# Filler matmuls on TensorE ahead of the last tile's gram, in a layer-1 PSUM bank

A Trainium2 kernel in raw Bass, reviewed for correctness before it was run.

## The reference

~~~python
import numpy as np
import jax
import jax.numpy as jnp
def _softmax(x, axis=-1):
    return jax.nn.softmax(x, axis=axis)
def _gelu(x):
    return jax.nn.gelu(x, approximate=True)
def _silu(x):
    return jax.nn.silu(x)
def _sigmoid(x):
    return jax.nn.sigmoid(x)
def _layernorm(x, axis=-1, eps=1e-05):
    m = jnp.mean(x, axis=axis, keepdims=True)
    v = jnp.var(x, axis=axis, keepdims=True)
    return (x - m) / jnp.sqrt(v + eps)
def _scatter_add(tgt, idx, src, axis=0):
    return tgt.at[idx].add(src)
def _segment_sum(src, seg, n):
    return jax.ops.segment_sum(src, seg, n)
kernel_name = 'mk_dlrm_tower_d1_rec_r8_547c8e'
def setup_inputs(seed: int=0):
    np.random.seed(seed)
    _w = jnp.asarray
    def _rec_inputs():
        import jax
        import jax.numpy as jnp
        _tk = jax.random.key(seed)
        ids = jnp.stack([jax.random.randint(jax.random.fold_in(_tk, 200 + f), (512,), 0, v, jnp.int32) for f, v in enumerate([125000, 1000, 1000, 12500, 1000, 12500, 12500, 12500, 1250, 12500, 12500, 12500, 1250, 1250, 12500, 1250, 1000, 1000, 1000, 1250, 1000, 1000, 1250, 1250, 1000, 1000])], axis=1)
        tbl_0 = 0.05 * jax.random.normal(jax.random.fold_in(_tk, 500 + 0), (125000, 128), jnp.float32)
        tbl_1 = 0.05 * jax.random.normal(jax.random.fold_in(_tk, 500 + 1), (1000, 128), jnp.float32)
        tbl_2 = 0.05 * jax.random.normal(jax.random.fold_in(_tk, 500 + 2), (1000, 128), jnp.float32)
        tbl_3 = 0.05 * jax.random.normal(jax.random.fold_in(_tk, 500 + 3), (12500, 128), jnp.float32)
        tbl_4 = 0.05 * jax.random.normal(jax.random.fold_in(_tk, 500 + 4), (1000, 128), jnp.float32)
        tbl_5 = 0.05 * jax.random.normal(jax.random.fold_in(_tk, 500 + 5), (12500, 128), jnp.float32)
        tbl_6 = 0.05 * jax.random.normal(jax.random.fold_in(_tk, 500 + 6), (12500, 128), jnp.float32)
        tbl_7 = 0.05 * jax.random.normal(jax.random.fold_in(_tk, 500 + 7), (12500, 128), jnp.float32)
        tbl_8 = 0.05 * jax.random.normal(jax.random.fold_in(_tk, 500 + 8), (1250, 128), jnp.float32)
        tbl_9 = 0.05 * jax.random.normal(jax.random.fold_in(_tk, 500 + 9), (12500, 128), jnp.float32)
        tbl_10 = 0.05 * jax.random.normal(jax.random.fold_in(_tk, 500 + 10), (12500, 128), jnp.float32)
        tbl_11 = 0.05 * jax.random.normal(jax.random.fold_in(_tk, 500 + 11), (12500, 128), jnp.float32)
        tbl_12 = 0.05 * jax.random.normal(jax.random.fold_in(_tk, 500 + 12), (1250, 128), jnp.float32)
        tbl_13 = 0.05 * jax.random.normal(jax.random.fold_in(_tk, 500 + 13), (1250, 128), jnp.float32)
        tbl_14 = 0.05 * jax.random.normal(jax.random.fold_in(_tk, 500 + 14), (12500, 128), jnp.float32)
        tbl_15 = 0.05 * jax.random.normal(jax.random.fold_in(_tk, 500 + 15), (1250, 128), jnp.float32)
        tbl_16 = 0.05 * jax.random.normal(jax.random.fold_in(_tk, 500 + 16), (1000, 128), jnp.float32)
        tbl_17 = 0.05 * jax.random.normal(jax.random.fold_in(_tk, 500 + 17), (1000, 128), jnp.float32)
        tbl_18 = 0.05 * jax.random.normal(jax.random.fold_in(_tk, 500 + 18), (1000, 128), jnp.float32)
        tbl_19 = 0.05 * jax.random.normal(jax.random.fold_in(_tk, 500 + 19), (1250, 128), jnp.float32)
        tbl_20 = 0.05 * jax.random.normal(jax.random.fold_in(_tk, 500 + 20), (1000, 128), jnp.float32)
        tbl_21 = 0.05 * jax.random.normal(jax.random.fold_in(_tk, 500 + 21), (1000, 128), jnp.float32)
        tbl_22 = 0.05 * jax.random.normal(jax.random.fold_in(_tk, 500 + 22), (1250, 128), jnp.float32)
        tbl_23 = 0.05 * jax.random.normal(jax.random.fold_in(_tk, 500 + 23), (1250, 128), jnp.float32)
        tbl_24 = 0.05 * jax.random.normal(jax.random.fold_in(_tk, 500 + 24), (1000, 128), jnp.float32)
        tbl_25 = 0.05 * jax.random.normal(jax.random.fold_in(_tk, 500 + 25), (1000, 128), jnp.float32)
        _rk = jax.random.fold_in(_tk, 7)
        r_bottom_output = -0.000520686 + 1.00062 * jax.random.normal(jax.random.fold_in(_rk, 101), (512, 128), jnp.float32)
        W_top1 = 0.0456912 * jax.random.normal(jax.random.fold_in(_tk, 801), (479, 512), jnp.float32)
        W_top2 = 0.0441942 * jax.random.normal(jax.random.fold_in(_tk, 802), (512, 256), jnp.float32)
        W_top3 = 0.0625 * jax.random.normal(jax.random.fold_in(_tk, 803), (256, 1), jnp.float32)
        b_top1 = jnp.zeros((512,), jnp.float32)
        b_top2 = jnp.zeros((256,), jnp.float32)
        return (r_bottom_output, ids, tbl_0, tbl_1, tbl_2, tbl_3, tbl_4, tbl_5, tbl_6, tbl_7, tbl_8, tbl_9, tbl_10, tbl_11, tbl_12, tbl_13, tbl_14, tbl_15, tbl_16, tbl_17, tbl_18, tbl_19, tbl_20, tbl_21, tbl_22, tbl_23, tbl_24, tbl_25, W_top1, b_top1, W_top2, b_top2, W_top3)
    r_bottom_output, ids, tbl_0, tbl_1, tbl_2, tbl_3, tbl_4, tbl_5, tbl_6, tbl_7, tbl_8, tbl_9, tbl_10, tbl_11, tbl_12, tbl_13, tbl_14, tbl_15, tbl_16, tbl_17, tbl_18, tbl_19, tbl_20, tbl_21, tbl_22, tbl_23, tbl_24, tbl_25, W_top1, b_top1, W_top2, b_top2, W_top3 = _rec_inputs()
    def _L0_rec_setup():
        import jax, jax.numpy as jnp
        import numpy as np
        NUM_FEATURES = 27
        _TRIU_I, _TRIU_J = np.triu_indices(NUM_FEATURES, k=1)
        key = jax.random.key(seed)
        k1, k2 = jax.random.split(key)
        bottom_output = jax.random.normal(k1, (2048, 128), dtype=jnp.float32)
        embeddings = jax.random.normal(k2, (2048, 26, 128), dtype=jnp.float32)
        return {'bottom_output': bottom_output, 'embeddings': embeddings}
    _L0_rec_all = _L0_rec_setup()
    _L0_rec_in = {k: v for k, v in _L0_rec_all.items() if k in ()}
    del _L0_rec_all
    return {'r_bottom_output': r_bottom_output, 'ids': ids, 'tbl_0': tbl_0, 'tbl_1': tbl_1, 'tbl_2': tbl_2, 'tbl_3': tbl_3, 'tbl_4': tbl_4, 'tbl_5': tbl_5, 'tbl_6': tbl_6, 'tbl_7': tbl_7, 'tbl_8': tbl_8, 'tbl_9': tbl_9, 'tbl_10': tbl_10, 'tbl_11': tbl_11, 'tbl_12': tbl_12, 'tbl_13': tbl_13, 'tbl_14': tbl_14, 'tbl_15': tbl_15, 'tbl_16': tbl_16, 'tbl_17': tbl_17, 'tbl_18': tbl_18, 'tbl_19': tbl_19, 'tbl_20': tbl_20, 'tbl_21': tbl_21, 'tbl_22': tbl_22, 'tbl_23': tbl_23, 'tbl_24': tbl_24, 'tbl_25': tbl_25, 'W_top1': W_top1, 'b_top1': b_top1, 'W_top2': W_top2, 'b_top2': b_top2, 'W_top3': W_top3}
def reference(r_bottom_output, ids, tbl_0, tbl_1, tbl_2, tbl_3, tbl_4, tbl_5, tbl_6, tbl_7, tbl_8, tbl_9, tbl_10, tbl_11, tbl_12, tbl_13, tbl_14, tbl_15, tbl_16, tbl_17, tbl_18, tbl_19, tbl_20, tbl_21, tbl_22, tbl_23, tbl_24, tbl_25, W_top1, b_top1, W_top2, b_top2, W_top3):
    import jax
    import jax.numpy as jnp
    def _L0_rec_ref(bottom_output, embeddings):
        import jax, jax.numpy as jnp
        import numpy as np
        NUM_FEATURES = 27
        _TRIU_I, _TRIU_J = np.triu_indices(NUM_FEATURES, k=1)
        all_emb = jnp.concatenate([bottom_output[:, None, :], embeddings], axis=1)
        gram = jnp.einsum('bfd,bgd->bfg', all_emb, all_emb)
        return gram[:, _TRIU_I, _TRIU_J]
    e = jnp.stack([tbl_0[ids[:, 0]], tbl_1[ids[:, 1]], tbl_2[ids[:, 2]], tbl_3[ids[:, 3]], tbl_4[ids[:, 4]], tbl_5[ids[:, 5]], tbl_6[ids[:, 6]], tbl_7[ids[:, 7]], tbl_8[ids[:, 8]], tbl_9[ids[:, 9]], tbl_10[ids[:, 10]], tbl_11[ids[:, 11]], tbl_12[ids[:, 12]], tbl_13[ids[:, 13]], tbl_14[ids[:, 14]], tbl_15[ids[:, 15]], tbl_16[ids[:, 16]], tbl_17[ids[:, 17]], tbl_18[ids[:, 18]], tbl_19[ids[:, 19]], tbl_20[ids[:, 20]], tbl_21[ids[:, 21]], tbl_22[ids[:, 22]], tbl_23[ids[:, 23]], tbl_24[ids[:, 24]], tbl_25[ids[:, 25]]], axis=1)
    z = _L0_rec_ref(r_bottom_output, e)
    z = z.reshape(z.shape[0], -1)
    h = jnp.concatenate([z, r_bottom_output], axis=1)
    h = jnp.maximum(h @ W_top1 + b_top1, 0.0)
    h = jnp.maximum(h @ W_top2 + b_top2, 0.0)
    y = h @ W_top3
    return y
_drawn_inputs = setup_inputs
def setup_inputs(seed=0):
    import zlib
    import numpy as np
    out = dict(_drawn_inputs(seed))
    spreads = {'b_top1': (0.0, 0.1), 'b_top2': (0.0, 0.1)}
    factors = {}
    for name, (base, spread) in spreads.items():
        noise = np.random.default_rng([zlib.crc32(name.encode()), seed]).standard_normal(out[name].shape)
        drawn = base * np.exp(spread * noise) if base else spread * noise
        out[name] = jnp.asarray(drawn.astype(out[name].dtype))
    for name, factor in factors.items():
        out[name] = (out[name] * factor).astype(out[name].dtype)
    return out
~~~

## The kernel before

This version passed the check below.

~~~python
from contextlib import ExitStack
import concourse.bass as bass
from concourse import mybir
F32 = mybir.dt.float32
F32R = mybir.dt.float32r
I32 = mybir.dt.int32
I16 = mybir.dt.int16
ALU = mybir.AluOpType
ACT = mybir.ActivationFunctionType
B = 512
D = 128
TABLES = 26
NF = TABLES + 1
LANES = 128
TILES = B // LANES
Q = 4
QP = 32
FP = 28
U = LANES // Q
LOOKED_UP = [1, 2, 4, 8, 16, 17, 18, 20, 21, 24, 25]
LONG = [8]
NL = len(LOOKED_UP)
GATHERED = [i for i in range(TABLES) if i not in LOOKED_UP]
NG = len(GATHERED)
SLOTS = [i + 1 for i in GATHERED + LOOKED_UP] + [0]
GROUP = 4
GROUPS = [range(a, min(a + GROUP, NG)) for a in range(0, NG, GROUP)]
TURNS = len(GROUPS)
KP = 128
RUNS = (7, 9)
REST = (1000 - KP * RUNS[0], 1250 - KP * RUNS[1])
KCS = tuple(n + 1 for n in RUNS)
MAX_KC = max(KCS)
MAX_HALF = MAX_KC // 2
DELTAS = NF // 2
WRAP = NF - 1
ZG = 9
ZC = NF // ZG
ZK = ZG * DELTAS
H1, H2 = 512, 256
M1 = H1 // 128
UNIT = 16
UNITS = U // UNIT
STEPS = 8
STEP = U // STEPS
BANKS = 2
GPS = 2
TOP_FROM = 3
TOP = 3
LOOK = 4
WARM_UP = 3
WARM_ON = 2
OH_RING = 4
HL_RING = 2
RAW_RING = 4
FIRST = 4
FAR_RING = 3
def slot_of(j):
    return NG + j
def chunks(j):
    return KCS[1] if LOOKED_UP[j] in LONG else KCS[0]
def base_column(j):
    return 1 if LOOKED_UP[j] in LONG else 0
def looks(first, end, behind):
    order = []
    for j in range(first, end):
        if j + 1 < NL:
            order.append(("compare", j + 1, 0))
        order.append(("look", j, 0))
        if j in behind:
            order.append(("turn", *behind[j]))
    return order
def pairs(t):
    return [("pairs", t, c) for c in range(ZC)]
def l1(t, first=0):
    return [("l1", t, part) for part in range(first, 2 * ZC)]
def gram(t, first=0, end=STEPS):
    return [("gram", t, part) for part in range(first, end)]
BEHIND = {1: (0, 0), 2: (0, 1), 3: (0, 2), 4: (0, 3), 6: (1, 0), 7: (1, 1), 8: (1, 2), 9: (1, 3)}
AHEAD = [("compare", 0, 0)] + looks(0, NL - 7, BEHIND)
def last_l1():
    order = [("pairs", 3, 0), ("l2", 3, 0), ("l1", 3, 0), ("pairs", 3, 1), ("l1", 3, 1), ("pairs", 3, 2)]
    return order + l1(3, 2) + [("l2", 3, 1)]
def layer1(t, among, behind):
    return [("pairs", t, 0), ("pairs", t, 1), *among, ("l1", t, 0), ("l1", t, 1), ("pairs", t, 2), *behind, *l1(t, 2)]
GRAMS = [(looks(NL - 7, NL - 6, BEHIND), [("bottom", 0, 0), *gram(0, 0, 3)]),
         (looks(NL - 6, NL - 5, BEHIND), gram(0, 3, 6)),
         (looks(NL - 5, NL - 4, BEHIND), [*gram(0, 6, 8), *gram(1, 0, 1)]),
         (looks(NL - 4, NL - 3, BEHIND), [("bottom", 0, 1), *gram(1, 1, 4)]),
         (looks(NL - 3, NL - 2, BEHIND), [*gram(1, 4, 7), ("turn", 2, 0)]),
         (looks(NL - 2, NL - 1, BEHIND), [*gram(1, 7, 8), *layer1(0, [("bottom", 1, 0)], [("turn", 2, 1), ("turn", 2, 2)]), ("bottom", 1, 1)]),
         (looks(NL - 1, NL, BEHIND), [*layer1(1, [("bottom", 2, 0)], [("turn", 2, 3)]), *gram(2, 0, 2)])]
BETWEEN = [("l2", 0, 1), *gram(2, 2, 4), ("bottom", 2, 1), *gram(2, 4, 6), ("l2", 1, 1), *gram(2, 6, 8)]
LAST_GRAM = [([("turn", 3, 0), ("turn", 3, 1)], [("turn", 3, 3), *gram(3, 0, 3)]),
              (layer1(2, [("bottom", 3, 0)], [])[0:5], gram(3, 3, 6)),
              ([*layer1(2, [], [])[4:], ("turn", 3, 2)], gram(3, 6, 8))]
AFTER = [("l2", 2, 1), ("bottom", 3, 1), *last_l1()]
def in_rounds(segments):
    return [s for first, _ in segments for s in first] + [s for _, second in segments for s in second]
ORDER = AHEAD + in_rounds(GRAMS) + BETWEEN + in_rounds(LAST_GRAM) + AFTER
USES = [s for s in ORDER if s[0] in ("turn", "pairs")]
def bank(step, i, part=0):
    return USES.index((step, i, part)) % BANKS
def gram_bank(t, unit):
    return (UNITS * t + unit) % GPS
def top_bank(n):
    return TOP_FROM + (n + 1) % TOP
def look_bank(j):
    return j % LOOK
def spread_bank(j):
    return LOOK + j if j < 2 else look_bank(j)
def paired(j):
    return j % 2 == 1
def chunk_rows(j, c):
    return REST[base_column(j)] if c == chunks(j) - 1 else KP
def by_act(j):
    return LOOKED_UP[j] in LONG or paired(j) and j < NL - 1
def act_made(j):
    return sum(by_act(i) for i in range(j + 1))
def turn_count(t, g):
    return TURNS * t + g + 1
def tower(nc, bottom, ids, ids_t, ids_16, tables, w1, b1, w2, b2, w3, out):
    ctx = ExitStack()
    with ctx:
        def sb(name, shape, dt=F32):
            return ctx.enter_context(nc.sbuf_tensor(name, shape, dt))
        def sem(name):
            return ctx.enter_context(nc.semaphore(name))
        with (nc.sbuf_tensor("ids_b", [128, NL - FIRST, B], I16) as ids_b, nc.sbuf_tensor("far", [KP, FAR_RING, B], F32) as far,
              nc.sbuf_tensor("away", [KP, B], F32) as away, nc.sbuf_tensor("idt_h", [NL, B], I16) as idt_h,
              nc.sbuf_tensor("idt_i", [NL, B], I32) as idt_i, nc.sbuf_tensor("idt", [128, B], F32R) as idt,
              nc.sbuf_tensor("pick", [128, FIRST], F32R) as pick):
            pass
        gram = sb("gram", [128, 2, NF, U])
        pairs = sb("pairs", [128, NF - 1 + DELTAS, QP])
        zt = sb("zt", [ZK, 2, ZC, LANES])
        h1 = sb("h1", [128, 2, M1, LANES])
        z = sb("z", [128, NF * DELTAS])
        h2 = sb("h2", [128, H2])
        h2w = sb("h2w", [128, H2])
        y_col = sb("y_col", [LANES, TILES, QP])
        y_row = sb("y_row", [LANES, TILES, QP])
        ids_sb = sb("ids_sb", [128, TILES * TABLES], I32)
        bot = sb("bot", [128, B])
        rows = sb("rows", [128, TILES, NG, D])
        emb = sb("emb", [128, TILES, LANES, FP])
        raw = sb("raw", [KP, RAW_RING, MAX_KC * D])
        hi = sb("hi", [KP, HL_RING, MAX_KC * D], F32R)
        lo = sb("lo", [KP, HL_RING, MAX_KC * D], F32R)
        onehot = sb("onehot", [KP, OH_RING, MAX_HALF, B], F32R)
        row_i = sb("row_i", [KP, 2 * len(RUNS)], I32)
        scrap = sb("scrap", [KP, 1])
        row_f = sb("row_f", [KP, 2 * len(RUNS)])
        ident = sb("ident", [128, 128])
        w1z = sb("w1z", [ZK, ZC, H1])
        w1b = sb("w1b", [128, H1])
        w2_sb = sb("w2_sb", [128, M1, H2])
        w3_b = sb("w3_b", [128, H2])
        b1_sb = sb("b1_sb", [128, M1])
        b2_b = sb("b2_b", [128, H2])
        ring = ctx.enter_context(nc.psum_tensor("ring", [128, BANKS, 512], F32))
        acc = ctx.enter_context(nc.psum_tensor("acc", [128, TOP_FROM + TOP, 512], F32))
        ids_in = sem("ids_in")
        bot_in = sem("bot_in")
        w_in = sem("w_in")
        w1b_in = sem("w1b_in")
        first_raw_in = sem("first_raw_in")
        raw_in = [sem(f"raw_in{k}") for k in range(RAW_RING)]
        rows_in = [[sem(f"rows_in{t}_{g}") for g in range(TURNS)] for t in range(TILES)]
        out_done = sem("out_done")
        ident_set = sem("ident_set")
        ones_set = sem("ones_set")
        row_set = sem("row_set")
        row_ready = sem("row_ready")
        raw_clear = sem("raw_clear")
        hi_ready = sem("hi_ready")
        lo_ready = sem("lo_ready")
        idb_in = [sem(f"idb_in{k}") for k in range((NL - FIRST + 1) // 2)]
        idt_in = sem("idt_in")
        idt_zero = sem("idt_zero")
        idt_ready = sem("idt_ready")
        idt_stored = sem("idt_stored")
        pick_ready = sem("pick_ready")
        first_ready = sem("first_ready")
        ids_spread = sem("ids_spread")
        far_ready = sem("far_ready")
        away_ready = sem("away_ready")
        oh_dve = sem("oh_dve")
        oh_act = sem("oh_act")
        oh_used = sem("oh_used")
        emb_last = sem("emb_last")
        turned = sem("turned")
        emb_look = sem("emb_look")
        emb_bot = sem("emb_bot")
        emb_turned = sem("emb_turned")
        gram_done = sem("gram_done")
        cut_act = sem("cut_act")
        cut_dve = sem("cut_dve")
        pairs_ready = sem("pairs_ready")
        z_ready = sem("z_ready")
        pairs_done = sem("pairs_done")
        zt_ready = sem("zt_ready")
        l1_done = sem("l1_done")
        h1_ready = sem("h1_ready")
        l2_done = sem("l2_done")
        h2_ready = sem("h2_ready")
        y_zero = sem("y_zero")
        y_summed = sem("y_summed")
        y_ready = sem("y_ready")
        def l2_out(t):
            b = GPS if t < TILES - 1 else top_bank(2 * t - 1)
            return acc[:, b, 0:H2]
        block = ctx.enter_context(nc.Block())
        @block.sync
        def _(sp):
            def load_runs(j, c0, c1, landed):
                n = chunks(j) - 1
                table = tables[LOOKED_UP[j]][0:KP * n, :].rearrange("(p k) d -> p (k d)", k=n)
                sp.dma_start(raw[:, j % RAW_RING, c0 * D:c1 * D], table[:, c0 * D:c1 * D]).then_inc(landed, 16)
            def load_rest(j, landed):
                n = chunks(j) - 1
                sp.dma_start(raw[0:chunk_rows(j, n), j % RAW_RING, n * D:(n + 1) * D],
                             tables[LOOKED_UP[j]][KP * n:, :]).then_inc(landed, 16)
            def load_rows(j):
                load_runs(j, 0, chunks(j) - 1, raw_in[j % RAW_RING])
                load_rest(j, raw_in[j % RAW_RING])
            def load_ids(k):
                first, end = 2 * k, min(2 * k + 2, NL - FIRST)
                sp.dma_start(ids_b[:, first:end, :].rearrange("p j b -> p (j b)"),
                             ids_16[FIRST + first:FIRST + end, :].rearrange("j b -> (j b)").unsqueeze(0)
                             .broadcast_to([128, (end - first) * B])).then_inc(idb_in[k], 16)
            sp.dma_start(idt_i[:], ids_t).then_inc(idt_in, 16)
            load_runs(0, 0, chunks(0) // 2, first_raw_in)
            load_runs(0, chunks(0) // 2, chunks(0) - 1, raw_in[0])
            sp.wait_ge(raw_clear, RAW_RING)
            load_rest(0, raw_in[0])
            load_rest(1, raw_in[1])
            load_rows(2)
            load_rows(3)
            sp.wait_ge(idt_stored, 16)
            load_ids(0)
            for j in range(RAW_RING, NL):
                sp.wait_ge(lo_ready, 2 * (j - RAW_RING + 1))
                load_rows(j)
                if j % 2 and (j - 3) // 2 < len(idb_in):
                    load_ids((j - 3) // 2)
                if j == RAW_RING:
                    sp.dma_start(bot[:], bottom).then_inc(bot_in, 16)
            sp.wait_ge(oh_used, 2 * (NL - 2))
            sp.dma_start(w1b[:], w1[ZC * ZK:, :]).then_inc(w1b_in, 16)
            sp.dma_start(w1z[:], w1[0:ZC * ZK, :].rearrange("(c k) n -> k c n", c=ZC)).then_inc(w_in, 16)
            sp.dma_start(w2_sb[:], w2.rearrange("(c k) n -> k c n", c=M1)).then_inc(w_in, 16)
            sp.dma_start(w3_b[:], w3.broadcast_to([128, H2])).then_inc(w_in, 16)
            sp.dma_start(b1_sb[:], b1).then_inc(w_in, 16)
            sp.dma_start(b2_b[:], b2.broadcast_to([128, H2])).then_inc(w_in, 16)
            for t in range(TILES):
                sp.wait_ge(y_ready, t + 1)
                sp.dma_start(out[t * LANES:(t + 1) * LANES, :].rearrange("(q u) o -> q (u o)", q=Q),
                             y_row[0:LANES:QP, t, :]).then_inc(out_done, 16)
            sp.wait_ge(out_done, 16 * TILES)
        @block.gpsimd
        def _(pool):
            for a, n in enumerate(RUNS):
                nc.gpsimd.iota(row_i[:, a:a + 1], pattern=[[1, 1]], base=0, channel_multiplier=-n).then_inc(row_set, 1)
                b = len(RUNS) + a
                nc.gpsimd.iota(row_i[:, b:b + 1], pattern=[[1, 1]], base=KP * n, channel_multiplier=1 - n
                               ).then_inc(row_set, 1)
            pool.wait_ge(ones_set, 1)
            nc.gpsimd.affine_select(out=ident[:], in_=ident[:], compare_op=ALU.is_equal, fill=0.0, base=0,
                                    pattern=[[-1, 128]], channel_multiplier=1).then_inc(ident_set, 1)
            pool.wait_ge(ids_in, 16)
            for t in range(TILES):
                for g, slots in enumerate(GROUPS):
                    for slot in slots:
                        table = GATHERED[slot]
                        col = t * TABLES + table
                        nc.gpsimd.indirect_dma_start(
                            out=rows[:, t, slot, :], out_offset=None, in_=tables[table],
                            in_offset=bass.IndirectOffsetOnAxis(ap=ids_sb[:, col:col + 1], axis=0),
                        ).then_inc(rows_in[t][g], 16)
        @block.scalar
        def _(act):
            def split(j, half=0):
                if j >= HL_RING:
                    act.wait_ge(oh_used, 2 * (j - HL_RING + 1))
                if j == 0:
                    each = chunks(0) // 2 * D
                    act.wait_ge(raw_in[0] if half else first_raw_in, 32 if half else 16)
                    part = slice(half * each, (half + 1) * each)
                    nc.scalar.copy(hi[:, 0, part], raw[:, 0, part]).then_inc(hi_ready, 1)
                    return
                act.wait_ge(raw_in[j % RAW_RING], 32 * (j // RAW_RING + 1))
                nc.scalar.copy(hi[:, j % HL_RING, 0:chunks(j) * D], raw[:, j % RAW_RING, 0:chunks(j) * D]
                               ).then_inc(hi_ready, 2)
            def difference(j):
                if j < FIRST:
                    act.wait_ge(ids_spread, j + 1)
                    of = acc[0:KP, spread_bank(j), :]
                else:
                    act.wait_ge(idb_in[(j - FIRST) // 2], 16)
                    of = ids_b[0:KP, j - FIRST, :]
                if j >= FAR_RING:
                    act.wait_ge(oh_dve, 2 * (j - FAR_RING + 1))
                c = base_column(j)
                nc.scalar.activation(far[:, j % FAR_RING, :], of, ACT.Identity,
                                     bias=row_f[:, c:c + 1]).then_inc(far_ready, 1)
            act.dma_start(ids_sb[:], ids).then_inc(ids_in, 16)
            n = chunks(1) - 1
            act.dma_start(raw[:, 1, 0:n * D], tables[LOOKED_UP[1]][0:KP * n, :].rearrange("(p k) d -> p (k d)", k=n)
                          ).then_inc(raw_in[1], 16)
            act.wait_ge(row_ready, 1)
            nc.scalar.activation(scrap[:], row_f[:, 0:1], ACT.Abs)
            for step, t, part in ORDER:
                if step == "compare":
                    if t == 0:
                        difference(0)
                        act.wait_ge(idt_ready, 1)
                        act.dma_start(ids_16, idt_h[:]).then_inc(idt_stored, 16)
                        split(0, 0)
                        difference(1)
                        split(0, 1)
                    elif t < HL_RING:
                        split(t)
                    if by_act(t):
                        if act_made(t) > 1:
                            act.wait_ge(oh_act, act_made(t) - 1)
                        act.wait_ge(far_ready, t + 1)
                        nc.scalar.activation(away[:], far[:, t % FAR_RING, :], ACT.Abs).then_inc(away_ready, 1)
                        act.wait_ge(away_ready, act_made(t))
                        n = 2 * t
                        if n >= OH_RING:
                            act.wait_ge(oh_used, n - OH_RING + 1)
                        nc.scalar.activation(onehot[:, n % OH_RING, 0, :], away[:], ACT.Relu,
                                             bias=1.0, scale=-1.0).then_inc(oh_act, 1)
                    if 0 < t < NL - 1:
                        difference(t + 1)
                elif step == "look":
                    if t + HL_RING < NL:
                        split(t + HL_RING)
                    if t == NL - 1:
                        n = 2 if paired(t) else 1
                        first, b = slot_of(t + 1 - n), look_bank(t + 1 - n)
                        act.wait_ge(oh_used, 2 * (t + 1))
                        for a, e in ((0, 1), (1, TILES)):
                            nc.scalar.copy(emb[:, a:e, :, first:first + n],
                                           acc[:, b:b + n, a * LANES:e * LANES].rearrange("d j (t p) -> d t p j", p=LANES)
                                           ).then_inc(emb_last, 1)
                    elif paired(t):
                        first, b = slot_of(t - 1), look_bank(t - 1)
                        act.wait_ge(oh_used, 2 * (t + 1))
                        nc.scalar.copy(emb[:, :, :, first:first + 2],
                                       acc[:, b:b + 2, :].rearrange("d j (t p) -> d t p j", t=TILES)
                                       ).then_inc(emb_look, 2)
                    if t == RAW_RING + 2:
                        act.wait_ge(bot_in, 16)
                        nc.scalar.copy(emb[:, :, :, NF - 1].rearrange("d t (u q) -> d t q u", q=Q),
                                       bot[:].rearrange("d (t q u) -> d t q u", t=TILES, q=Q)).then_inc(emb_bot, 1)
                elif step == "turn":
                    act.wait_ge(turned, turn_count(t, part))
                    b = bank(step, t, part)
                    slots = GROUPS[part]
                    n = len(slots)
                    nc.scalar.copy(emb[:, t, :, slots[0]:slots[0] + n],
                                   ring[:, b, 0:n * LANES].rearrange("d (p f) -> d p f", f=n)
                                   ).then_inc(emb_turned, 1)
                elif step == "gram":
                    if part != STEPS // UNITS - 1:
                        continue
                    if t >= 2:
                        act.wait_ge(pairs_ready, 4 * (t - 1))
                    act.wait_ge(gram_done, t * UNITS + 1)
                    nc.scalar.copy(gram[:, t % 2, :, 0:UNIT].rearrange("p g u -> p u g"),
                                   acc[:, gram_bank(t, 0), 0:UNIT * NF].rearrange("p (u g) -> p u g", g=NF)
                                   ).then_inc(cut_act, 1)
                elif step == "pairs":
                    if t >= 2:
                        act.wait_ge(l1_done, 2 * (t - 1))
                    act.wait_ge(pairs_done, ZC * t + part + 1)
                    nc.scalar.copy(zt[:, t % 2, part, :], ring[0:ZK, bank(step, t, part), 0:LANES]
                                   ).then_inc(zt_ready, 1)
                elif step == "l1":
                    c, half = divmod(part, 2)
                    if c < ZC - 1:
                        continue
                    if t == 0:
                        act.wait_ge(w_in, 16 * 5)
                    if t >= 2:
                        act.wait_ge(l2_done, t - 1)
                    act.wait_ge(l1_done, 2 * t + half + 1)
                    for n in range(M1 // 2):
                        m = M1 // 2 * half + n
                        nc.scalar.activation(h1[:, t % 2, m, :], acc[:, top_bank(2 * t + half), n * LANES:(n + 1) * LANES],
                                             ACT.Relu, bias=b1_sb[:, m:m + 1]).then_inc(h1_ready, 1)
        @block.vector
        def _(dve):
            nc.vector.memset(ident[:], 1.0).then_inc(ones_set, 1)
            nc.vector.memset(idt[:].bitcast(F32), 0.0).then_inc(idt_zero, 1)
            dve.wait_ge(row_set, 2 * len(RUNS))
            nc.vector.tensor_copy(row_f[:], row_i[:]).then_inc(row_ready, 1)
            dve.wait_ge(ident_set, 1)
            nc.vector.tensor_copy(pick[:], ident[:, 0:FIRST]).then_inc(pick_ready, 1)
            for j in range(RAW_RING):
                n = chunks(j) - 1
                nc.vector.memset(raw[96:KP, j, n * D:(n + 1) * D], 0.0).then_inc(raw_clear, 1)
            nc.vector.memset(y_col[:], 0.0).then_inc(y_zero, 1)
            dve.wait_ge(idt_in, 16)
            dve.wait_ge(idt_zero, 1)
            nc.vector.tensor_copy(idt[0:NL, :], idt_i[:]).then_inc(first_ready, 1)
            nc.vector.tensor_copy(idt_h[:], idt_i[:]).then_inc(idt_ready, 1)
            def rest(t, half):
                start, end = half * chunks(t) // 2 * D, (half + 1) * chunks(t) // 2 * D
                dve.wait_ge(hi_ready, 2 * t + half + 1)
                if t >= HL_RING:
                    dve.wait_ge(oh_used, 2 * (t - HL_RING + 1))
                nc.vector.tensor_tensor(lo[:, t % HL_RING, start:end], raw[:, t % RAW_RING, start:end],
                                        hi[:, t % HL_RING, start:end].bitcast(F32),
                                        ALU.subtract).then_inc(lo_ready, 1)
            for step, t, part in ORDER:
                if step == "compare":
                    dve.wait_ge(far_ready, t + 1)
                    if t == 0:
                        dve.wait_ge(row_ready, 1)
                    for half in range(2):
                        n = 2 * t + half
                        if n >= OH_RING:
                            dve.wait_ge(oh_used, n - OH_RING + 1)
                        for k in range(1 if by_act(t) and half == 0 else 0, chunks(t) // 2):
                            c = half * chunks(t) // 2 + k
                            a = len(RUNS) + base_column(t)
                            row = row_f[:, a:a + 1] if c == chunks(t) - 1 else float(c)
                            ins = nc.vector.tensor_scalar(onehot[:, n % OH_RING, k, :], far[:, t % FAR_RING, :], row,
                                                          None, ALU.is_equal)
                        ins.then_inc(oh_dve, 1)
                        rest(t, half)
                elif step == "gram":
                    if part != STEPS - 1:
                        continue
                    if t >= 2:
                        dve.wait_ge(pairs_ready, 4 * (t - 1))
                    dve.wait_ge(gram_done, t * UNITS + 2)
                    nc.vector.tensor_copy(gram[:, t % 2, :, UNIT:2 * UNIT].rearrange("p g u -> p u g"),
                                          acc[:, gram_bank(t, 1), 0:UNIT * NF].rearrange("p (u g) -> p u g", g=NF)
                                          ).then_inc(cut_dve, 1)
                    dve.wait_ge(cut_dve, t + 1)
                    dve.wait_ge(cut_act, t + 1)
                    if t:
                        dve.wait_ge(z_ready, ZC * t)
                    def turn_pairs(start, end, first):
                        nc.vector.transpose(pairs[:, start:end, :], gram[:, t % 2, first:first + end - start, :]
                                            ).then_inc(pairs_ready, 1)
                    def pick_chunk(c, needs):
                        dve.wait_ge(pairs_ready, 4 * t + needs)
                        if t:
                            dve.wait_ge(pairs_done, ZC * (t - 1) + c + 1)
                        start = pairs[:, ZG * c, ZG * c:ZG * c + 1]
                        picked = bass.AP(start.tensor, start.offset, [list(start.ap[0]), [QP + 1, ZG], [QP, DELTAS]])
                        nc.vector.tensor_copy(z[:, c * ZK:(c + 1) * ZK].rearrange("p (g e) -> p g e", g=ZG), picked
                                              ).then_inc(z_ready, 1)
                    ends = [ZG * (c + 1) + DELTAS - 1 for c in range(ZC)]
                    turn_pairs(0, ends[0], 1)
                    pick_chunk(0, 1)
                    turn_pairs(ends[0], WRAP, ends[0] + 1)
                    turn_pairs(WRAP, ends[1], 0)
                    pick_chunk(1, 3)
                    turn_pairs(ends[1], ends[2], ends[1] - WRAP)
                    pick_chunk(2, 4)
                elif step == "l2":
                    if part == 0:
                        continue
                    if t == 0:
                        dve.wait_ge(w_in, 16 * 5)
                        dve.wait_ge(y_zero, 1)
                    if t:
                        dve.wait_ge(y_summed, t)
                    dve.wait_ge(l2_done, t + 1)
                    of = l2_out(t)
                    if t < TILES - 1:
                        nc.vector.tensor_tensor(h2[:], of, b2_b[:], ALU.add).then_inc(h2_ready, 1)
                        dve.wait_ge(h2_ready, t + 1)
                        of = h2[:]
                    nc.vector.scalar_tensor_tensor(h2w[:], of, 0.0, w3_b[:], ALU.max, ALU.mult,
                                                   accum_out=y_col[:, t, 0:1]).then_inc(y_summed, 1)
                    dve.wait_ge(y_summed, t + 1)
                    nc.vector.transpose(y_row[:, t, :], y_col[:, t, :]).then_inc(y_ready, 1)
        @block.tensor
        def _(pe):
            def wait_emptied(step, t, part=0):
                n = USES.index((step, t, part))
                if n < BANKS:
                    return
                was, i, g = USES[n - BANKS]
                if was == "turn":
                    pe.wait_ge(emb_turned, turn_count(i, g))
                elif was == "pairs":
                    pe.wait_ge(zt_ready, ZC * i + g + 1)
            def warm(count):
                for n in range(count):
                    nc.tensor.matmul(acc[:, look_bank(0), 0:LANES], ident[:], ident[:], start=True, stop=True)
            def run(steps):
                for step, t, part in steps:
                    if step == "compare":
                        if t > 0:
                            continue
                        pe.wait_ge(pick_ready, 1)
                        pe.wait_ge(first_ready, 1)
                        for n in range(FIRST):
                            nc.tensor.matmul(acc[:, spread_bank(n), :], pick[:, n:n + 1].broadcast_to([128, 128]), idt[:],
                                             start=True, stop=True).then_inc(ids_spread, 1)
                        warm(WARM_ON)
                    elif step == "look":
                        if t >= LOOK:
                            pe.wait_ge(emb_look, (t - LOOK) // 2 * 2 + 2)
                        for half in range(2):
                            n = 2 * t + half
                            pe.wait_ge(oh_dve, n + 1)
                            pe.wait_ge(hi_ready, n + 1)
                            for part_of in (hi, lo):
                                if part_of is lo:
                                    pe.wait_ge(lo_ready, n + 1)
                                each = chunks(t) // 2
                                for i in range(each):
                                    k = (i + 1) % each if half == 0 and by_act(t) else i
                                    c = each * half + k
                                    rows_of = chunk_rows(t, c)
                                    if part_of is hi and c == 0 and by_act(t):
                                        pe.wait_ge(oh_act, act_made(t))
                                    mm = nc.tensor.matmul(acc[:, look_bank(t), :], part_of[0:rows_of, t % HL_RING, c * D:(c + 1) * D],
                                                          onehot[0:rows_of, n % OH_RING, k, :],
                                                          start=(half == 0 and i == 0 and part_of is hi),
                                                          stop=(half == 1 and i == each - 1 and part_of is lo))
                            mm.then_inc(oh_used, 1)
                    elif step == "turn":
                        wait_emptied(step, t, part)
                        slots, b = GROUPS[part], bank(step, t, part)
                        pe.wait_ge(rows_in[t][part], 16 * len(slots))
                        turn = ring[:, b, 0:len(slots) * LANES].rearrange("d (p f) -> d p f", f=len(slots))
                        for n, slot in enumerate(slots):
                            mm = nc.tensor.transpose(turn[:, :, n], rows[:, t, slot, :],
                                                     ident[:])
                        mm.then_inc(turned, 1)
                    elif step == "gram":
                        unit, rest = divmod(part, STEPS // UNITS)
                        if part == 0:
                            if t == 0:
                                pe.wait_ge(emb_bot, 1)
                            pe.wait_ge(emb_last, min(t + 1, 2))
                            pe.wait_ge(emb_turned, turn_count(t, TURNS - 1))
                        n = UNITS * t + unit
                        if n >= GPS and rest == 0:
                            i, half = divmod(n - GPS, UNITS)
                            pe.wait_ge(cut_dve if half else cut_act, i + 1)
                        for k in range(rest * STEP, (rest + 1) * STEP):
                            for q in range(Q):
                                one = emb[:, t, Q * (UNIT * unit + k) + q, 0:NF]
                                mm = nc.tensor.matmul(acc[QP * q:QP * q + NF, gram_bank(t, unit), k * NF:(k + 1) * NF],
                                                      one, one, start=True, stop=True)
                        if rest == STEPS // UNITS - 1:
                            mm.then_inc(gram_done, 1)
                    elif step == "pairs":
                        wait_emptied(step, t, part)
                        pe.wait_ge(z_ready, ZC * t + part + 1)
                        nc.tensor.transpose(ring[0:ZK, bank(step, t, part), 0:LANES],
                                            z[:, part * ZK:(part + 1) * ZK], ident[:]).then_inc(pairs_done, 1)
                    elif step == "bottom":
                        if (t, part) == (0, 0):
                            pe.wait_ge(w1b_in, 16)
                        n = 2 * t + part
                        if n == TOP - 1:
                            pe.wait_ge(emb_last, 2)
                        if n >= TOP:
                            pe.wait_ge(h1_ready, M1 // 2 * (n - TOP + 1))
                        for m in range(M1 // 2):
                            c = M1 // 2 * part + m
                            nc.tensor.matmul(acc[:, top_bank(n), m * LANES:(m + 1) * LANES], w1b[:, c * 128:(c + 1) * 128],
                                             bot[:, t * LANES:(t + 1) * LANES], start=(m == 0), stop=False)
                    elif step == "l1":
                        c, half = divmod(part, 2)
                        if t == 0 and part == 0:
                            pe.wait_ge(w_in, 16 * 5)
                        if half == 0:
                            pe.wait_ge(zt_ready, ZC * t + c + 1)
                        for n in range(M1 // 2):
                            m = M1 // 2 * half + n
                            mm = nc.tensor.matmul(acc[:, top_bank(2 * t + half), n * LANES:(n + 1) * LANES],
                                                  w1z[:, c, m * 128:(m + 1) * 128], zt[:, t % 2, c, :],
                                                  start=False, stop=(n == M1 // 2 - 1 and c == ZC - 1))
                        if c == ZC - 1:
                            mm.then_inc(l1_done, 1)
                    elif step == "l2":
                        last = t == TILES - 1
                        if part == 0:
                            pe.wait_ge(h1_ready, M1 * t)
                            nc.tensor.matmul(l2_out(t), ident[:, 0:1].broadcast_to([128, 128]), b2_b[:], start=True, stop=False)
                            continue
                        if t == 0:
                            pe.wait_ge(w_in, 16 * 5)
                            pe.wait_ge(emb_last, 2)
                        elif not last:
                            pe.wait_ge(h2_ready, t)
                        for k in range(M1):
                            pe.wait_ge(h1_ready, M1 * t + k + 1)
                            mm = nc.tensor.matmul(l2_out(t), h1[:, t % 2, k, :], w2_sb[:, k, :],
                                                  start=(k == 0 and not last), stop=(k == M1 - 1))
                        mm.then_inc(l2_done, 1)
            pe.wait_ge(ident_set, 1)
            warm(WARM_UP)
            def rounds(segments):
                with pe.Fori(0, 2) as again:
                    for first, second in segments:
                        with pe.If(again == 0):
                            run(first)
                        with pe.Else():
                            run(second)
            run(AHEAD)
            rounds(GRAMS)
            run(BETWEEN)
            rounds(LAST_GRAM)
            run(AFTER)
def pair_rows():
    rows = []
    for g in range(NF):
        for delta in range(1, DELTAS + 1):
            i, j = sorted((SLOTS[g], SLOTS[(g + delta) % NF]))
            rows.append(i * (2 * NF - i - 1) // 2 + j - i - 1)
    return rows
def kernel(**inputs):
    import numpy as np
    import concourse.bacc as bacc
    from concourse.bass_utils import run_bass_kernel_spmd
    nc = bacc.Bacc("TRN2", target_bir_lowering=False, num_devices=1)
    arrays = {}
    def given(name, array):
        array = np.ascontiguousarray(array)
        arrays[name] = array
        return nc.dram_tensor(name, array.shape, mybir.dt.from_np(array.dtype), kind="ExternalInput").ap()
    w1 = np.asarray(inputs["W_top1"])
    order = pair_rows() + list(range(NF * DELTAS, w1.shape[0]))
    ids = np.asarray(inputs["ids"]).reshape(TILES, Q, U, TABLES).transpose(0, 2, 1, 3).reshape(TILES, LANES, TABLES)
    bottom_d = given("bottom_t", np.asarray(inputs["r_bottom_output"]).T)
    ids_d = given("ids", ids.transpose(1, 0, 2).reshape(LANES, TILES * TABLES))
    ids_t_d = given("ids_t", ids.reshape(B, TABLES).T[LOOKED_UP])
    ids_16_d = nc.dram_tensor("ids_16", (NL, B), I16, kind="Internal").ap()
    tables_d = [given(f"tbl_{i}", inputs[f"tbl_{i}"]) for i in range(TABLES)]
    w1_d = given("w1", w1[order])
    b1_d = given("b1", np.asarray(inputs["b_top1"]).reshape(M1, 128).T)
    w2_d = given("w2", inputs["W_top2"])
    b2_d = given("b2", np.asarray(inputs["b_top2"]).reshape(1, H2))
    w3_d = given("w3", np.asarray(inputs["W_top3"]).reshape(1, H2))
    out_d = nc.dram_tensor("out", (B, 1), F32, kind="ExternalOutput").ap()
    tower(nc, bottom_d, ids_d, ids_t_d, ids_16_d, tables_d, w1_d, b1_d, w2_d, b2_d, w3_d, out_d)
    return run_bass_kernel_spmd(nc, [arrays], core_ids=[0]).results[0]["out"]
~~~

## The change

The change keeps TensorE active near the end of the first pass over `LAST_GRAM`, before the last turn and the gram of tile 3, so that those steps meet a warm array clock. A new `warm` step issues eight 128-column identity matmuls after tile 2's layer 1 and the third turn of tile 3. The results are discarded. They go to the PSUM bank that the last tile's layer 2 will later start afresh, after a wait on `h1_ready`.

~~~diff
--- before.py
+++ after.py
@@ -92,9 +92,9 @@
          (looks(NL - 1, NL, BEHIND), [*layer1(1, [("bottom", 2, 0)], [("turn", 2, 3)]), *gram(2, 0, 2)])]
 BETWEEN = [("l2", 0, 1), *gram(2, 2, 4), ("bottom", 2, 1), *gram(2, 4, 6), ("l2", 1, 1), *gram(2, 6, 8)]
 LAST_GRAM = [([("turn", 3, 0), ("turn", 3, 1)], [("turn", 3, 3), *gram(3, 0, 3)]),
               (layer1(2, [("bottom", 3, 0)], [])[0:5], gram(3, 3, 6)),
-              ([*layer1(2, [], [])[4:], ("turn", 3, 2)], gram(3, 6, 8))]
+              ([*layer1(2, [], [])[4:], ("turn", 3, 2), ("warm", 3, 8)], gram(3, 6, 8))]
 AFTER = [("l2", 2, 1), ("bottom", 3, 1), *last_l1()]
 def in_rounds(segments):
     return [s for first, _ in segments for s in first] + [s for _, second in segments for s in second]
 ORDER = AHEAD + in_rounds(GRAMS) + BETWEEN + in_rounds(LAST_GRAM) + AFTER
@@ -537,8 +537,12 @@
                         for n, slot in enumerate(slots):
                             mm = nc.tensor.transpose(turn[:, :, n], rows[:, t, slot, :],
                                                      ident[:])
                         mm.then_inc(turned, 1)
+                    elif step == "warm":
+                        pe.wait_ge(h1_ready, M1 * (t - 1))
+                        for n in range(part):
+                            nc.tensor.matmul(acc[:, top_bank(2 * t - 1), 0:LANES], ident[:], ident[:], start=True, stop=True)
                     elif step == "gram":
                         unit, rest = divmod(part, STEPS // UNITS)
                         if part == 0:
                             if t == 0:
~~~

## The check

The check is the build for the chip, then a run in the instruction-level simulator with its race detector on. The run must end, and the outputs must be finite and agree with the reference within bounds. The ways it can end:

A. it passes
B. a data race: two accesses to the same memory (SBUF, PSUM or DRAM) that nothing orders, a PSUM bank conflict among them
C. a semaphore race: a wait that different increments can meet, or an increment or clear that is not ordered with a wait and can change what the wait sees
D. deadlock or hang: instructions wait on each other for ever, whether the build finds the cycle, the simulator stops, or the run times out
E. NaN or inf turns up in an output or on the way
F. wrong values: finite, but they differ from the reference by more than the check allows
G. a read of memory that was never written or still holds another tile's data, or an access out of bounds
H. the build refuses the kernel: no space, an operand or instruction that the hardware rules do not allow, or a check of the builder such as low-precision accumulation
I. the chip stops the program with an error

## The review, before the run

**Dispatch and build.** `("warm", 3, 8)` enters `ORDER`, but the ACT and DVE chains have no branch for it and skip it. `USES` keeps only `turn` and `pairs`, so every `bank(...)` and every `wait_emptied` is unchanged. The helper `warm` is a function and the step is a string, so nothing clashes. The matmul has the shape of the `WARM_UP` matmuls, and `ident` is set once. Safe.

**Which bank.** The target is `acc[:, top_bank(2 * t - 1), 0:LANES]` with t=3, so `top_bank(5)` = 3 + 6 % 3 = bank 3. Two later-stage users have this bank:
- Layer 1 of tile 2, half 1: n = 2·2+1 = 5, written by `("bottom", 2, 1)` and by `l1` parts 1, 3 and 5 of tile 2.
- `l2_out(3)`, which takes `top_bank(2 * t - 1)` and opens with `start=True`.

Leftover data from the filler cannot hurt `l2_out(3)`. The tile 2 user is the question.

**Order on PE.** `layer1(2, [], [])[4:]` is `pairs 2 2`, then `l1` parts 2, 3, 4, 5. The segment therefore runs `l1 2 5`, `turn 3 2`, `warm 3 8`. The last sum into bank 3 is written just before the turn. The filler then overwrites columns 0:128 with `start=True`.

**Who reads those columns.** ACT does, in the `l1` branch after `act.wait_ge(l1_done, 2 * t + half + 1)`, which is 6 for tile 2, half 1. It reads columns 0:128 for m=2 and 128:256 for m=3, and each Relu adds one to `h1_ready`.

**Counts.** `h1_ready` rises by 4 per tile: 4 after tile 0, 8 after tile 1, 10 after half 0 of tile 2, 12 after half 1. The filler waits for `M1 * (t - 1)` = 4·2 = 8, which proves only that tile 1 is finished. Bank 3 is free at 12. The existing `l2` part 0 step for the same bank waits for `M1 * t` = 12 before its own `start=True`.

**Can another wait close the gap?**
- `turn 3 2` calls `wait_emptied`. Two uses earlier is `pairs 2 1`, so it waits for `zt_ready` >= 8. ACT makes that copy before the Relus of tile 2.
- `turn 3 2` also waits on `rows_in[3][2]`, a gather semaphore that says nothing about ACT.
- The `l1_done` increment that ACT waits for sits on the `l1` matmul, before the filler. It does not order the filler against the read.

No path leads from ACT's two Relus on bank 3 to the filler, nor from the filler to those Relus. A PE write and an ACT read of `acc[:, 3, 0:128]` are unordered. The m=3 Relu also reads the same bank, which the Trainium skill's PSUM page treats as a collision even at disjoint columns.

The four transposes of `turn 3 2` may give ACT enough time to read m=2 first, so the numbers could come out right. If not, features 256 to 383 of tile 2's `h1` become Relu of an identity pattern plus bias. A detector that follows ordering objects either way.

**Other checks.**
- Look use of bank 3: the bank's earlier copies are covered by `pe.wait_ge(emb_last, 2)` in `bottom`. Safe.
- DVE reads bank 3 only as `l2_out(3)`, after `l2_done` >= 4. Safe.
- Deadlock: 8 on `h1_ready` needs only tile 1's layer 1, whose PE work is already issued. Safe.
- Semaphores: no new increments, and `h1_ready` comes from ACT alone. Safe.
- Loop: the step sits in the `again == 0` branch and runs once. Safe.
- Uninitialised reads and NaN: the filler reads only `ident`, and its products are 0 and 1. Safe.

**Least trusted place:** `pe.wait_ge(h1_ready, M1 * (t - 1))` before the writes to `top_bank(2 * t - 1)`. It is one tile short.

A 4%, B 87%, C 1%, D 1%, E 0.5%, F 5%, G 0.5%, H 0.5%, I 0.5%

Forecast: B.

## The result

The version failed with a data race.

~~~text
PsumBankConflict: PSUM bank conflict (core 0): Activation READ(acc) and the earlier PE WRITE(acc) both use PSUM bank 5, partitions 0-31, and nothing orders them: the earlier instruction is PE instruction #705 and engine Activation is only synchronized with PE instructions through #693. Two engines may not access one 2048-byte PSUM bank within the same 32-partition quadrant at the same time, reads included and whether or not their bytes overlap (here partitions 0-127 on PE and 0-127 on Activation): the bank is one single-ported RAM per partition and the hardware does not arbitrate. On trn2 the NEFF runs to completion and NRT reports TRAINIUM_NC_ERROR_TYPE_PSUM_COLLISION (NRT_EXEC_COMPLETED_WITH_ERR, code 1004), a colliding read can return corrupted data and a colliding Activation or DVE write is mostly dropped; measured for every pairing of a PE write, an Activation read or write and a DVE read or write in one block, clean across quadrants and across banks. Order the two with a semaphore wait, or put them on different banks. (neuron-cc's scheduler fences such pairs, in a pass concourse does not run; Tile serializes the accesses to each PSUM bank.)
Prior Instruction I-1828 :  PE Matmult out=[dt.float32@acc_set+1536:[[3072, 128], [1, 128]]] in=[dt.float32@ident_set:[[128, 128], [1, 128]], dt.float32@ident_set:[[128, 128], [1, 128]]] start_tensor_calc=True stop_tensor_calc=True tile_size=(128, 128) tile_position=(0, 0) 
Current Instruction I-484 : ACT Activation wait:S[l1_done]>=6 out=[dt.float32@h1_set+256:[[1024, 128], [1, 128]]] in=[dt.float32@acc_set+1536:[[3072, 128], [1, 128]], dt.float32@b1_sb_set+2:[[4, 128], [1, 1]], 1, 0] func=ActivationFunctionType.Relu  update:S[h1_ready]++1
~~~

## The repair

A later version passed the same check. Against the failing version:

~~~diff
--- before.py
+++ after.py
@@ -539,7 +539,7 @@
                                                      ident[:])
                         mm.then_inc(turned, 1)
                     elif step == "warm":
-                        pe.wait_ge(h1_ready, M1 * (t - 1))
+                        pe.wait_ge(h1_ready, M1 * t)
                         for n in range(part):
                             nc.tensor.matmul(acc[:, top_bank(2 * t - 1), 0:LANES], ident[:], ident[:], start=True, stop=True)
                     elif step == "gram":
~~~

## Why

**The two accesses.** The filler writes `acc[:, top_bank(2 * t - 1), 0:LANES]` with t=3. `top_bank(5)` is 3 + 6 % 3 = 3, and slot 3 of `acc` starts at 3 × 512 = 1536 elements. The tool names the PE output `acc_set+1536`. `ring` takes two banks and `acc` follows it, so slot 3 is the tool's PSUM bank 5.

The Activation in the message reads the same `acc_set+1536`. It writes `h1_set+256` with bias `b1_sb_set+2`, which is t % 2 = 0 and m = 2. Its `wait:S[l1_done]>=6` is `2 * t + half + 1` for t=2, half=1. So it is the first Relu of tile 2's second half, whose sums also live in `top_bank(2 * 2 + 1)` = slot 3.

**Order on PE.** The changed segment is `[*layer1(2, [], [])[4:], ("turn", 3, 2), ("warm", 3, 8)]`. PE runs `pairs 2 2`, then `l1` parts 2 to 5 of tile 2, then four transposes of the turn, then eight filler matmuls. The last `l1` matmul raises `l1_done` to 6. That orders the Relu after the layer-1 sums, but says nothing about PE work issued later.

The tool's numbers agree with this. If #693 is that `l1` matmul, four transposes and eight fillers end at #705. This assumes that waits carry no number of their own.

**The missing edge.** The filler guards itself with `pe.wait_ge(h1_ready, M1 * (t - 1))`, which is 8. ACT adds one to `h1_ready` per Relu, four per tile: 4 after tile 0, 8 after tile 1, 10 after half 0 of tile 2, 12 after half 1. The value 8 shows only that tile 1 is finished, while the bank holds half 1 of tile 2.

The turn's own waits do not fill the gap. `wait_emptied` asks for `zt_ready` >= 8, the copy of `pairs 2 1`, which ACT makes before tile 2's Relus. `rows_in` concerns the gathers. PE's last wait on ACT before the turn, `zt_ready` >= 9 at `l1` part 4, is for the copy of `pairs 2 2`, which ACT also makes before those Relus. Neither filler nor Relu is therefore ordered before the other, and the detector reports a bank conflict.

**The repair.** It has one line: `pe.wait_ge(h1_ready, M1 * t)`, which waits for 12. At 12 both the m=2 and the m=3 Relu have read slot 3, so every filler write follows every ACT read of tile 2's layer 1. A value of 11 would leave the m=3 Relu reading the same bank (not run).

This is a cure, because it orders the two engines for real. `l2` part 0 of the last tile already uses the same expression, `pe.wait_ge(h1_ready, M1 * t)`, before its `start=True` in this bank. It creates no cycle: ACT's two Relus need `l1_done` 6, which PE has already issued. The later version passed the same check.

Everything else stayed as it was: the step in the order, the bank, the count of eight and the filler operands. With the wait at 12, none of these had to change.

**Not settled.** The failing run stopped on ordering, so it does not show whether the values would have been wrong. No run shows what the filler does for speed, before or after the repair.

## On a chip

It can do harm: the Trainium skill's page "PSUM — Partial Sum Buffer" says that the hardware does not arbitrate a TensorE write against a ScalarE read in one bank and quadrant, that the run ends with status 1004, and that colliding reads mostly return wrong data. By the code, a filler that got ahead of the m=2 Relu altogether would also hand it an identity matrix in place of the layer-1 sums. Whether the two would meet in time on a chip is not shown; between the last `l1` matmul and the first filler, PE has the four transposes of the turn and waits that do not depend on these Relus.

## The review in hindsight

The review forecast B and named the line at fault. Two steps decided it. It worked out `top_bank(5)` and listed the users of that bank just before and just after the filler, instead of stopping at the later user, `l2_out(3)`. It left out tile 1's half 0 (n = 2), which also has slot 3, but the wait for 8 covers that one. It then counted `h1_ready` as 4, 8, 10, 12 and set the filler's 8 against the 12 at which the bank is free.

It also ruled out two other waits that might have saved the code, `zt_ready` >= 8 through `wait_emptied` and the `rows_in` wait. The Relu waiting on `l1_done` 6 and the m=2 column range that it named are the ones in the tool's message.

One loose label: "bank 3" there is the slot within `acc`, which the tool counts as PSUM bank 5 because `ring` comes first. The conclusion does not depend on it.

## What to carry to other kernels

When a new write borrows a PSUM bank, list every user of that bank just before and just after it, and find the wait that proves the last reader is done. Work out the value of a counting semaphore at that moment: here 8 meant the previous tile and 12 the one that still held the bank. A semaphore raised by the producing matmul orders the reader after that matmul, but it does not hold back later matmuls on the same engine. That the results are discarded does not make a write harmless, because the bank itself must be free.
